# Transformer block: retention, cross-attention and mixture-of-experts feed-forward

A Trainium2 kernel in raw Bass, and a series of changes to it. Each change is traced through the code, then its result is given.

The kernel runs three stages in turn on one core, retention, cross-attention and a feed-forward with shared and routed experts, while the activations of all eight batches stay in `x_all`. Each engine has its own program, and within a stage explicit semaphores order the transfer of SBUF buffers and PSUM banks between them. In `cross_attention` a batch is a loop over four head groups and thirteen context chunks, in which scores, exponentials and value products alternate with listed work items for the next group and the next batch. The lists in `plans` fix one item order for PE and the vector engine, the items rotate over three PSUM banks, and `drained` counts the items that are finished. The sync engine reloads the single context buffer `ctxT` once a batch and passes split operands through `q_dram` and `k_dram`.

## The inputs

The reference program's inputs, by name, type and shape:

~~~text
x: float32 [8, 512, 256]
ctx_1024: float32 [8, 1601, 256]
L0_attn_past_kv: float32 [16, 16, 16]
L0_attn_W_qkv: float32 [256, 768]
L0_attn_gn_weight: float32 [16]
L0_attn_gn_bias: float32 [16]
L0_xattn_Wq: float32 [256, 256]
L0_xattn_bq: float32 [256]
L0_xattn_Wk: float32 [256, 256]
L0_xattn_bk: float32 [256]
L0_xattn_Wv: float32 [256, 256]
L0_xattn_bv: float32 [256]
L0_xattn_Wo: float32 [256, 256]
L0_xattn_bo: float32 [256]
L0_ffn_gate_w: float32 [8, 256]
L0_ffn_lb_bias: float32 [8]
L0_ffn_expert_gate_w: float32 [8, 128, 256]
L0_ffn_expert_up_w: float32 [8, 128, 256]
L0_ffn_expert_down_w: float32 [8, 256, 128]
L0_ffn_shared_gate_w: float32 [256, 256]
L0_ffn_shared_up_w: float32 [256, 256]
L0_ffn_shared_down_w: float32 [256, 256]
~~~

## The kernel

This version passes the check below. Parts that the changes do not touch are left out, as marked.

~~~python
from contextlib import ExitStack
import numpy as np
import concourse.bass as bass
from concourse import mybir
F32 = mybir.dt.float32
BF16 = mybir.dt.bfloat16
F32R = mybir.dt.float32r
ALU = mybir.AluOpType
ACT = mybir.ActivationFunctionType
AX = mybir.AxisListType
P = 128
B, T, D, H = 8, 512, 256, 16
HD = D // H
TT = T // P
KT = D // P
HT = P // HD
NT = B * TT
S = 1601
SC = -(-S // P)
EPS = 1e-5
def widths(total, step):
    return [min(step, total - i) for i in range(0, total, step)]
R_BANKS = 6
SPLIT_PASSES = ((1, 0), (0, 1), (0, 0))
Y_BANKS = (7, 6)
R_ITEMS = 36
R_LINKS = 19
def retention(nc, x_all, ln2, io):
    with ExitStack() as ctx:
        def sb(name, shape, dt=F32):
            return ctx.enter_context(nc.sbuf_tensor(name, shape, dt))
        def sem(name):
            return ctx.enter_context(nc.semaphore(name))
        ps = ctx.enter_context(nc.psum_tensor("r_ps", [P, 8, 512], F32))
# ... lines 35 to 85 left out
        NCONST = 10
        block = ctx.enter_context(nc.Block())
        @block.sync
        def _(sp):
            sp.dma_start(x_all[:, 0:TT, :], io["x"][0].rearrange("(n p) d -> p n d", p=P)).then_inc(x_loaded, 16)
            sp.dma_start(ident[:], io["ident"]).then_inc(ident_loaded, 16)
            sp.dma_start(wqkv[:], io["wqkv"].rearrange("(k p) n -> p k n", p=P)).then_inc(rw_loaded, 16)
# ... lines 93 to 101 left out
        def _(pe):
            def v_of(c, f):
                return vz[:, c, f * HT // 2:(f + 1) * HT // 2, 0:4:3, :]
# ... lines 105 to 114 left out
            def stats(b):
                pe.wait_ge(stats_ready, b + 1)
                pe.matmul(ps[:, R_BANKS, 0:2], meanw[:], rs2[:], start=True, stop=True).then_inc(stats_filled, 1)
# ... lines 118 to 130 left out
            def batch(b, last=False):
# ... lines 132 to 134 left out
                def bank():
                    if not (first and KT + k[0] < R_BANKS):
                        pe.wait_ge(drained, start + (k[0] - R_BANKS + 1))
                    k[0] += 1
                    return (KT + k[0] - 1) % R_BANKS
                pe.wait_ge(drained, start if first else start - 1)
                for part in range(2):
                    if part and not first:
# ... lines 143 to 216 left out
        @block.scalar
        def _(act):
            def root(n):
                act.wait_ge(var_ready, n)
                nc.scalar.activation(std[:], var[:], ACT.Sqrt).then_inc(std_ready, 1)
            def widen(b, f):
                act.wait_ge(drained, KT + b * R_ITEMS + (f + 1))
                for h in range(HT):
                    ins = nc.scalar.activation(qwide[:, f, h, :], qT[:, f, :], ACT.Copy, scale=headmask[:, h:h + 1])
                    ins.then_inc(q_wide, 1)
            act.wait_ge(rw_loaded, 16)
            nc.scalar.activation(w_parts[0][:], wqkv[:], ACT.Copy).then_inc(rw_rounded, 1)
            root(1)
            act.wait_ge(consts, 16 * NCONST)
            widen(0, 0)
            widen(0, 1)
# ... lines 233 to 246 left out
        def _(pool):
# ... lines 248 to 257 left out
            def group_norm(b):
                pool.wait_ge(affine_ready, b + 1)
                nc.gpsimd.tensor_tensor(pool_carrier[:], ga[:], gbm[:], ALU.add)
                for f in range(KT):
                    nc.gpsimd.tensor_scalar(y[:, f, :], rT[:, f, :], ga[:, f:f + 1], gbm[:, f:f + 1],
                                            ALU.mult, ALU.add).then_inc(y_ready, 1)
            decay_q(0)
            with pool.Fori(1, B) as b:
# ... lines 266 to 269 left out
        def _(dve):
            steps = [0]
            base = [0]
            def link(ins):
                steps[0] += 1
                ins.then_inc(link_r, 1)
                dve.wait_ge(link_r, base[0] + steps[0])
            def carry_wait():
                nc.vector.memset(carrier[:], 0.0)
            def row_moments(b):
# ... lines 280 to 285 left out
                link(ins)
                nc.vector.tensor_scalar(var[:], lmv[:, :, 1], EPS, None, ALU.add).then_inc(var_ready, 1)
            def normalise_moments(b):
                dve.wait_ge(x_loaded, b * 16 + 16)
                row_moments(b)
            def normalise(b, n):
                dve.wait_ge(std_ready, n)
                link(nc.vector.reciprocal(rstd[:], std[:]))
                for t in range(TT):
                    ins = nc.vector.tensor_scalar(xn[:, t, :], x_all[:, bass.ds(b * TT + t, 1), :].rearrange("p o d -> p (o d)"),
                                                  lmv[:, t, 0:1], rstd[:, t:t + 1], ALU.subtract, ALU.mult)
                ins.then_inc(xn_ready, 1)
            def second_moments(b):
                for half in range(2):
                    dve.wait_ge(y_filled, b * 2 + (half + 1))
                    xb = x_all[:, bass.ds(b * TT + 2 * half, 2), :]
                    nc.vector.tensor_tensor(xb, xb, ps[:, Y_BANKS[half], :].rearrange("p (t d) -> p t d", t=2),
                                            ALU.add).then_inc(x1_ready, 1)
                dve.wait_ge(x1_ready, b * 2 + 2)
                carry_wait()
                row_moments(b)
            def keep_second(b, n):
                out = ln2[:, bass.ts(b, TT), :]
                nc.vector.tensor_copy(out[:, :, 0], lmv[:, :, 0])
                dve.wait_ge(std_ready, n)
                link(nc.vector.reciprocal(out[:, :, 1], std[:]))
            def batch_moments(items):
# ... lines 313 to 316 left out
                nc.vector.scalar_tensor_tensor(out=rs2[:, 1:2], in0=rmv[:, 0:1], scalar=rmv[:, 0:1],
                                               in1=rmv[:, 1:2], op0=ALU.mult, op1=ALU.add).then_inc(stats_ready, 1)
            def batch_variance(b):
                dve.wait_ge(stats_filled, b + 1)
                link(nc.vector.tensor_copy(gs2[:], ps[:, R_BANKS, 0:2]))
                link(nc.vector.tensor_scalar(rmv[:, 0:1], gs2[:, 0:1], gs2[:, 0:1], None, ALU.mult))
                link(nc.vector.tensor_scalar(rmv[:, 1:2], gs2[:, 1:2], rmv[:, 0:1], EPS, ALU.subtract, ALU.add))
                nc.vector.tensor_copy(var[:], rmv[:, 1:2].broadcast_to([P, TT])).then_inc(var_ready, 1)
            def batch_affine(n):
                dve.wait_ge(std_ready, n)
                link(nc.vector.reciprocal(rstd[:], std[:]))
                link(nc.vector.tensor_scalar(ga[:], gw[:], rstd[:, 0:1], None, ALU.mult))
                link(nc.vector.tensor_scalar(gbm[:], ga[:], gs2[:, 0:1], None, ALU.mult))
                nc.vector.tensor_tensor(gbm[:], gb[:], gbm[:], ALU.subtract).then_inc(affine_ready, 1)
            def keep_xnT(f, o):
                link(nc.vector.tensor_copy(xnT[0][:, f, :], ps[:, o, :]))
                nc.vector.tensor_tensor(xnT[1][:, f, :], ps[:, o, :], xnT[0][:, f, :],
                                        ALU.subtract).then_inc(drained, 1)
            def batch(b, roots, first=False, last=False):
                k = [0]
                start = KT + b * R_ITEMS
                def item():
                    dve.wait_ge(filled, start + (k[0] + 1))
                    k[0] += 1
                    return (KT + k[0] - 1) % R_BANKS
# ... lines 342 to 362 left out
                def states(c):
                    for f in range(KT):
# ... lines 365 to 368 left out
                        else:
                            link(nc.vector.tensor_tensor(stmp[:], ps[:, o, 0:P], blockmask[:], ALU.mult))
                            nc.vector.scalar_tensor_tensor(out=state[:, c + 1, f, :], in0=state[:, c, f, :],
                                                           scalar=chunkdecay[:, f:f + 1], in1=stmp[:],
                                                           op0=ALU.mult, op1=ALU.add).then_inc(drained, 1)
                            dve.wait_ge(drained, start + k[0])
                def output(c):
                    o = item()
                    nc.vector.tensor_copy(rT[:, :, c * P:(c + 1) * P],
                                          ps[:, o, 0:D].rearrange("p (f t) -> p f t", f=KT))
                    nc.vector.bn_stats(rbst[:, c, :], ps[:, o, 0:D]).then_inc(drained, 1)
                scores(0)
                scores(1)
# ... lines 382 to 430 left out
G = 4
GH = H // G
KPARTS = [0, 1, 0, 2, 0, 1]
QPARTS = [0, 0, 1, 0, 2, 1]
NB = len(KPARTS)
XR = NB * HD
MR = 3
FULL = S // 512
TAIL = S - FULL * 512
W_BANKS = 3
COLS = [(i * 512, w) for i, w in enumerate(widths(S, 512))]
V_RUNS = [(0, 2), (2, 2), (4, 2), (6, 2), (8, 2), (10, 1), (11, 1), (12, 1)]
SPLITS = KT + KT * len(COLS)
K_CHUNKS = (1, 3, 6, 8)
V_CHUNKS = ((1, 12), (1, 12), (2, 12), (2, 12), (3, 1), (3, 3), (3, 6), (3, 8))
def next_group_items(g):
    out = []
    for j in range(GH):
        out += [("max", g, j, t, i) for t in range(TT) for i in range(FULL)] + [("tails", g, j)]
    return out
def projection_items():
    q = [("xnT", f) for f in range(KT)] + [("q", f) for f in range(KT)]
    k = [("k", f, i) for f in range(KT) for i in range(len(COLS))]
    v = [("v", i) for i in range(len(V_RUNS))]
    return q, k, v
def work_of(prev, following):
    plan = [[[] for _ in range(SC)] for _ in range(G)]
    q, k, v = projection_items()
    if prev:
        plan[0][1].append(("norm", G - 1))
        plan[0][3] += [("oT", 0), ("oT", 1)]
        plan[0][5].append(("wo", 0))
        plan[0][6].append(("wo", 1))
    if following:
        plan[0][7] += q[0:2]
        plan[0][10].append(q[2])
        plan[0][12].append(q[3])
        for n, item in enumerate(k):
            plan[1 + n // len(COLS)][K_CHUNKS[n % len(COLS)]].append(item)
        for item, (g, c) in zip(v, V_CHUNKS):
            plan[g][c].append(item)
    for g in range(1, G):
        plan[g][1].append(("norm", g - 1))
    for g in range(G):
        if g < G - 1 or following:
            todo = next_group_items((g + 1) % G)
            for c in range(SC - 2):
                m = 5 if c < 8 else 4
                plan[g][c] += todo[:m]
                todo = todo[m:]
            assert not todo
            plan[g][SC - 2].append(("shift", (g + 1) % G))
    return plan
def order(plan):
    return [item for group in plan for chunk in group for item in chunk]
def prologue_items():
    q, k, v = projection_items()
    return q + k + v + next_group_items(0) + [("shift", 0)]
N_PRO = len(prologue_items())
N_FIRST = len(order(work_of(False, True)))
N_MID = len(order(work_of(True, True)))
PREV = N_MID - N_FIRST
X_LINKS = 22
S_ITEMS = 2 * SC * G
def cross_attention(nc, x_all, ln2, io):
    assert N_MID % W_BANKS == 0
    with ExitStack() as ctx:
        def sb(name, shape, dt=F32):
            return ctx.enter_context(nc.sbuf_tensor(name, shape, dt))
        def sem(name):
            return ctx.enter_context(nc.semaphore(name))
        ps = ctx.enter_context(nc.psum_tensor("x_ps", [P, 8, 512], F32))
        PV, WORK = 4, 5
# ... lines 504 to 529 left out
        k_dram = nc.dram_tensor("k_parts", [B, KT, 3, P, S], BF16, kind="Internal").ap()
        q_dram = nc.dram_tensor("q_parts", [B, KT, 3, P, T], BF16, kind="Internal").ap()
# ... lines 532 to 542 left out
        NCONST = 9
        KQ = 16 * 2 * NB
        plans = {"first": work_of(False, True), "mid": work_of(True, True), "last": work_of(True, False)}
        def start_of(b):
            return N_PRO if isinstance(b, int) and b == 0 else b * N_MID + N_PRO - PREV
        def bank_of(b, n):
            return WORK + ((N_PRO if isinstance(b, int) and b == 0 else N_PRO - PREV) + n) % W_BANKS
        def position(kind, item):
            return order(plans[kind]).index(item)
# ... lines 552 to 561 left out
        def _(sp):
# ... lines 563 to 566 left out
            def load_ctx(b):
                sp.dma_start(ctxT[:], io["ctxT"][b].rearrange("(k p) c -> p k c", p=P)).then_inc(ctx_loaded, 16)
            def spill_q(b):
                sp.wait_ge(split_done, b * SPLITS + KT)
                sp.dma_start(q_dram[b].rearrange("k j p t -> p (k j) t"),
                             qp[:].rearrange("p k j t -> p (k j) t")).then_inc(q_spilled, 16)
            def spill_k(b, f):
                sp.wait_ge(split_done, b * SPLITS + KT + (f + 1) * len(COLS))
                sp.dma_start(k_dram[b, f].rearrange("j p t -> p j t"), kp[:, f]).then_inc(k_spilled[f], 16)
# ... lines 576 to 586 left out
            def attended(b, g):
                sp.wait_ge(s_filled, b * S_ITEMS + (g + 1) * 2 * SC)
            def load_shift(b, g, done):
                sp.wait_ge(drained, done)
                for j in range(GH):
                    sp.dma_start(qst[g][XR:XR + MR, j, :], mrows[j * MR:(j + 1) * MR, :]).then_inc(m_loaded, 16)
# ... lines 593 to 595 left out
            spill_q(0)
            for f in range(KT):
                spill_k(0, f)
                load_group(0, 2 * f)
                load_group(0, 2 * f + 1)
            load_shift(0, 0, N_PRO)
            def batch(b, kind):
                start = start_of(b)
                if kind != "last":
                    if kind == "first":
                        sp.wait_ge(drained, N_PRO)
                    else:
                        sp.wait_ge(drained, start - 1)
                    load_ctx(b + 1)
                if kind != "first":
                    attended(b - 1, G - 1)
                    load_group(b, G - 1)
                for g in range(G):
                    if kind != "last":
                        if g == 1:
                            spill_q(b + 1)
                            spill_k(b + 1, 0)
                        if g >= 1:
                            if g > 1:
                                attended(b, g - 1)
                            load_group(b + 1, g - 1)
                        if g == 2:
                            spill_k(b + 1, 1)
                    if g < G - 1 or kind != "last":
                        load_shift(b, (g + 1) % G, start + (position(kind, ("shift", (g + 1) % G)) + 1))
# ... lines 626 to 630 left out
        def _(pe):
# ... lines 632 to 696 left out
            def batch(b, kind):
                start = start_of(b)
                plan = plans[kind]
                k = [0]
                def values(g, q):
                    if q == 0:
                        if not (kind == "first" and g == 0):
                            pe.wait_ge(pv_evac, b * G + g)
                        pe.wait_ge(v_ready, b * 2 * G + 2 * (g + 1))
                    pe.wait_ge(exp_done, b * S_ITEMS + (g * 2 * SC + 2 * (q + 1)))
                    w = min(P, S - q * P)
                    for j in range(GH):
                        slot = (g * 2 * SC + 2 * q + j // 2) % 4
                        m = pe.matmul(ps[32 * j:32 * j + HD + 1, PV, :], vst[g][0:w, q, j, :],
                                      probs[0:w, slot, j % 2, :], start=q == 0, stop=q == SC - 1)
                    m.then_inc(pv_used, 1)
                def fill(g, items):
                    for item in items:
                        nxt = (g + 1) % G
                        if item == ("max", nxt, 0, 0, 0):
                            pe.wait_ge(kq_loaded[nxt], (b + (g == G - 1)) * KQ + KQ)
                        if item[0] == "shift":
                            pe.wait_ge(mparts_ready, b * G + (g + 2))
                        if item[0] == "norm":
                            pe.wait_ge(pv_evac, b * G + g)
                        pe.wait_ge(drained, start + (k[0] - W_BANKS + 1))
                        work(item, bank_of(b, k[0]), b, b + 1, lambda i: start + (position(kind, i) + 1))
                        k[0] += 1
                for g in range(G):
                    pe.wait_ge(m_loaded, b * 16 * GH * G + 16 * GH * (g + 1))
                    for c in range(SC):
                        w = min(P, S - c * P)
                        for pair in range(2):
                            n = g * 2 * SC + 2 * c + pair
                            if not (kind == "first" and n < 2):
                                pe.wait_ge(exp_done, b * S_ITEMS + (n - 1))
                            for h in range(2):
                                m = pe.matmul(ps[0:w, 2 * (n % 2) + h, :], kst[g][:, 2 * pair + h, c * P:c * P + w],
                                              qst[g][:, 2 * pair + h, :], start=True, stop=True)
                            m.then_inc(s_filled, 1)
                            fill(g, plan[g][c][0:2] if pair == 0 else plan[g][c][2:3])
                        if c:
                            values(g, c - 1)
                        fill(g, plan[g][c][3:])
                    values(g, SC - 1)
            batch(0, "first")
            with pe.Fori(1, B - 1) as b:
                batch(b, "mid")
            batch(B - 1, "last")
            n = start_of(B - 1) + len(order(plans["last"]))
            end = [("norm", G - 1), ("oT", 0), ("oT", 1), ("wo", 0), ("wo", 1)]
            pe.wait_ge(pv_evac, B * G)
            for i, item in enumerate(end):
                pe.wait_ge(drained, n + i - W_BANKS + 1)
                work(item, WORK + (n + i) % W_BANKS, B - 1, B, lambda it: n + end.index(it) + 1)
        @block.scalar
        def _(act):
            def batch(b, kind):
                for g in range(G):
                    for c in range(SC):
                        w = min(P, S - c * P)
                        for pair in range(2):
                            n = g * 2 * SC + 2 * c + pair
                            act.wait_ge(s_filled, b * S_ITEMS + (n + 1))
                            if not (kind == "first" and n // 2 < 2):
                                act.wait_ge(pv_used, b * (S_ITEMS // 2) + (n // 2 - 1))
                            nc.scalar.activation(probs[0:w, n % 4, :, :], ps[0:w, 2 * (n % 2):2 * (n % 2) + 2, :],
                                                 ACT.Exp, scale=HD ** -0.5).then_inc(exp_done, 1)
# ... lines 765 to 768 left out
        def _(pool):
# ... lines 770 to 780 left out
            def place_v(g):
                for rows, lo, hi in ((P, 0, SC - 1), (S - (SC - 1) * P, SC - 1, SC)):
                    cols = slice(g * GH * HD, (g + 1) * GH * HD)
                    nc.gpsimd.tensor_tensor(
                        vst[g][0:rows, lo:hi, :, 0:HD],
                        v_all[0:rows, lo:hi, cols].rearrange("p c (j d) -> p c j d", d=HD),
                        bv[0:rows, cols].rearrange("p (j d) -> p j d", d=HD).unsqueeze(1).broadcast_to(
                            [rows, hi - lo, GH, HD]), ALU.add).then_inc(v_ready, 1)
            pool.wait_ge(ones_set, 6)
            at0 = lambda i: prologue_items().index(i) + 1
# ... lines 791 to 793 left out
            def batch(b, kind):
                start = start_of(b)
                at = lambda i: start + (position(kind, i) + 1)
                if kind != "first":
                    pool.wait_ge(pv_used, b * (S_ITEMS // 2))
                    place_v(G - 1)
                if kind != "last":
                    splits(b + 1, at)
                    pool.wait_ge(drained, at(("v", len(V_RUNS) - 1)))
                    for g in range(G - 1):
                        pool.wait_ge(pv_used, b * (S_ITEMS // 2) + SC * (g + 1))
                        place_v(g)
            batch(0, "first")
# ... lines 807 to 812 left out
            def link(ins):
                steps[0] += 1
                ins.then_inc(link_x, 1)
                dve.wait_ge(link_x, base[0] + steps[0])
            def normalise(b):
                for t in range(TT):
                    row = bass.ds(b * TT + t, 1)
                    ins = nc.vector.tensor_scalar(
                        xn[:, t, :], x_all[:, row, :].rearrange("p o d -> p (o d)"),
                        ln2[:, row, 0:1].rearrange("p o d -> p (o d)"), ln2[:, row, 1:2].rearrange("p o d -> p (o d)"),
                        ALU.subtract, ALU.mult)
                ins.then_inc(xn_ready, 1)
            def first_part(o, dst, bias, n, b1, w):
                nc.vector.tensor_scalar(dst, o[:, 0:w], bias, None, ALU.add)
                if not (isinstance(b1, int) and b1 == 0 and n < 2):
                    dve.wait_ge(split_done, b1 * SPLITS + (n - 1))
                return nc.vector.tensor_scalar(rest[:, n % 2, 0:w], o[:, 0:w], bias, None, ALU.add)
# ... lines 830 to 902 left out
            def evacuate(groups):
                dve.wait_ge(pv_used, groups)
                return nc.vector.tensor_copy(ou[:], ps[:, PV, :]).then_inc(pv_evac, 1)
            def batch(b, kind):
                start = start_of(b)
                plan = plans[kind]
                k = 0
                for g in range(G):
                    if not (kind == "first" and g == 0):
                        evacuate(b * (S_ITEMS // 2) + g * SC)
                    for c in range(SC):
                        if g == 0 and c == 5 and kind != "last":
                            normalise(b + 1)
                        for item in plan[g][c]:
                            work(item, bank_of(b, k), b, b + 1, start + (k + 1), b * G + (g + 1))
                            k += 1
# ... lines 919 to 931 left out
E = 8
TOPK = 2
SH = 2
HID = E + SH
NG = NT // TT
UNCHOSEN = -1e30
LEAD = 2
SHARED = SH * NG
def feed_forward(nc, x_all, io, out):
    with ExitStack() as ctx:
        def sb(name, shape, dt=F32):
            return ctx.enter_context(nc.sbuf_tensor(name, shape, dt))
        def sem(name):
            return ctx.enter_context(nc.semaphore(name))
        def parts(name, shape):
            return [sb(name + part, shape, F32R) for part in ("_rounded", "_rest")]
        ps = ctx.enter_context(nc.psum_tensor("f_ps", [P, 8, 512], F32))
        GATE, UP, DOWN, MISC = 0, 2, 4, 6
# ... lines 950 to 975 left out
        wmean = sb("f_wmean", [P, 2 * E])
        off = sb("f_off", [P, NT, E], BF16)
        offT = sb("f_offT", [E, T], BF16)
        act_g = sb("f_act_g", [P, 2, T])
        hid_whole = sb("f_hid_whole", [P, 2, T])
        hid = parts("f_hid", [P, 2, T])
        consts, stored, link_f = sem("f_consts"), sem("f_stored"), sem("f_link")
        var_ready, std_ready, xn_ready = sem("f_var"), sem("f_std_ready"), sem("f_xn_ready")
        turned, xs_drained, xnT_rounded, xnT_split = sem("turned"), sem("xs_drained"), sem("xnT_rounded"), sem("xnT_split")
        logits_filled, logits_drained = sem("logits_filled"), sem("logits_drained")
        logits_ready, score_ready, sums_ready, off_ready = (sem("logits_ready"), sem("score_ready"),
                                                            sem("sums_ready"), sem("off_ready"))
        sums_filled, off_filled, off_turned = sem("sums_filled"), sem("off_filled"), sem("off_turned")
        ws_loaded, w_loaded, w_rounded, w_split = sem("ws_loaded"), sem("w_loaded"), sem("w_rounded"), sem("w_split")
        wd_scaled = sem("wd_scaled")
        gate_filled, up_filled, silu_done, hid_done = (sem("gate_filled"), sem("up_filled"), sem("silu_done"),
                                                       sem("hid_done"))
        hid_rounded, hid_split, hid_used = sem("hid_rounded"), sem("hid_split"), sem("hid_used")
        down_filled, down_drained = sem("down_filled"), sem("down_drained")
        NCONST = 6
        S_SPLITS = 3
        def shared_parts(part):
            return (wg[part][:, :, E * P:], wu[part][:, :, E * P:], wd[part][:, E:, :])
        def routed(w):
            return w[:, :, 0:E * P]
        block = ctx.enter_context(nc.Block())
        @block.sync
        def _(sp):
            sp.dma_start(ident[:], io["ident"]).then_inc(consts, 16)
            for n, name in enumerate(("wg", "wu")):
                sp.dma_start(raw_s[:, n], io[name][:, E * P:].rearrange("(k p) n -> p k n", p=P)).then_inc(ws_loaded, 16)
            sp.dma_start(raw_s[:, 2], io["wd"][E * P:].rearrange("(k p) n -> p k n", p=P)).then_inc(ws_loaded, 16)
            sp.dma_start(gate_w[:], io["gate_w"].rearrange("(k p) n -> p k n", p=P)).then_inc(consts, 16)
# ... lines 1009 to 1015 left out
            with sp.Fori(0, NG) as n:
                sp.wait_ge(down_drained, (NG + n) * 2 + 2)
                sp.dma_start(out[n].rearrange("(t p) d -> p t d", p=P), x_all[:, bass.ts(n, TT), :]).then_inc(stored, 16)
            sp.wait_ge(stored, 16 * NG)
        @block.tensor
        def _(pe):
            def product(out_, lhs, rhs, last=True):
# ... lines 1023 to 1026 left out
                return m
            def turn(n, first=False):
                pe.wait_ge(xn_ready, n + 1)
                if not first:
                    pe.wait_ge(logits_drained, n)
                for f in range(KT):
                    for t in range(TT):
                        m = pe.transpose(ps[:, MISC + f, t * P:(t + 1) * P], xn[:, t, f * P:(f + 1) * P], ident[:])
                    m.then_inc(turned, 1)
            def to_logits(n):
                pe.wait_ge(xs_drained, n * KT + KT)
                for t in range(TT):
                    for kk in range(KT):
                        m = pe.matmul(ps[:, MISC, t * E:(t + 1) * E], xs[:, kk, t * P:(t + 1) * P],
                                      gate_w[:, kk, :], start=kk == 0, stop=kk == KT - 1)
                m.then_inc(logits_filled, 1)
            def gate_up(n, j, number, buf, first=False):
                cols = bass.ts(n, T)
                if not first:
                    pe.wait_ge(silu_done, number - 1)
                m = product(ps[:, GATE + buf, :], lambda part, kk: wg[part][:, kk, j * P:(j + 1) * P],
                            lambda part, kk: xnT[part][:, kk, cols], j >= E)
                if j < E:
                    if j == 0:
                        pe.wait_ge(off_turned, n + 1)
                    m = pe.matmul(ps[:, GATE + buf, :], pickb[:, j * P:(j + 1) * P], offT[:], start=False, stop=True)
                m.then_inc(gate_filled, 1)
                if not first:
                    pe.wait_ge(hid_done, number - 1)
                product(ps[:, UP + buf, :], lambda part, kk: wu[part][:, kk, j * P:(j + 1) * P],
                        lambda part, kk: xnT[part][:, kk, cols]).then_inc(up_filled, 1)
            def down(j, number, buf, start, stop, group, first=False):
                pe.wait_ge(hid_split, number + 1)
                for t in range(TT):
                    if start and not first and t % 2 == 0:
                        pe.wait_ge(down_drained, group * 2 - 2 + (t // 2 + 1))
                    for n, (l, r) in enumerate(SPLIT_PASSES):
                        m = pe.matmul(ps[:, DOWN + t // 2, (t % 2) * D:(t % 2 + 1) * D],
                                      hid[l][:, buf, t * P:(t + 1) * P], wd[r][:, j, :],
                                      start=start and n == 0 and t % 2 == 0,
                                      stop=stop and n == len(SPLIT_PASSES) - 1 and t % 2 == 1, skip_group_check=True)
                    if stop and t == 1:
                        m.then_inc(down_filled, 1)
                m.then_inc(hid_used, 1)
            pe.wait_ge(consts, 16 * NCONST)
            turn(0, True)
            to_logits(0)
            turn(1)
            pe.wait_ge(w_split, S_SPLITS)
            pe.wait_ge(xnT_split, KT)
            gate_up(0, E, 0, 0, True)
            to_logits(1)
            gate_up(0, E + 1, 1, 1, True)
            down(E, 0, 0, True, False, 0, True)
            with pe.Fori(2, NG) as n:
                turn(n)
                pe.wait_ge(xnT_split, n * KT)
                gate_up(n - 1, E, n * SH - 2, 0)
                down(E + 1, n * SH - 3, 1, False, True, n - 2)
                to_logits(n)
                gate_up(n - 1, E + 1, n * SH - 1, 1)
                down(E, n * SH - 2, 0, True, False, n - 1)
            pe.wait_ge(xnT_split, NG * KT)
            gate_up(NG - 1, E, SHARED - 2, 0)
            down(E + 1, SHARED - 3, 1, False, True, NG - 2)
            gate_up(NG - 1, E + 1, SHARED - 1, 1)
            down(E, SHARED - 2, 0, True, False, NG - 1)
            down(E + 1, SHARED - 1, 1, False, True, NG - 1)
# ... lines 1095 to 1121 left out
        def _(act):
            def silu(number, buf, first=False):
                act.wait_ge(gate_filled, number + 1)
                if not first:
                    act.wait_ge(hid_done, number - 1)
                nc.scalar.activation(act_g[:, buf, :], ps[:, GATE + buf, :], ACT.Silu).then_inc(silu_done, 1)
            def round_hid(number, buf, first=False):
                act.wait_ge(hid_done, number + 1)
                if not first:
                    act.wait_ge(hid_used, number - 1)
                nc.scalar.activation(hid[0][:, buf, :], hid_whole[:, buf, :], ACT.Copy).then_inc(hid_rounded, 1)
            def round_xnT(n):
                for f in range(KT):
                    act.wait_ge(xs_drained, n * KT + (f + 1))
                    nc.scalar.activation(xnT[0][:, f, bass.ts(n, T)], xs[:, f, :], ACT.Copy).then_inc(xnT_rounded, 1)
            act.wait_ge(ws_loaded, 16 * S_SPLITS)
            for n, w in enumerate(shared_parts(0)):
                nc.scalar.activation(w, raw_s[:, n], ACT.Copy).then_inc(w_rounded, 1)
            act.wait_ge(var_ready, 1)
            nc.scalar.activation(std[:], mv[:, :, 1], ACT.Sqrt).then_inc(std_ready, 1)
            for n, w in enumerate((wg, wu)):
                act.wait_ge(w_loaded, 16 * (n + 1))
                nc.scalar.activation(routed(w[0]), raw[:], ACT.Copy).then_inc(w_rounded, 1)
                if n == 0:
                    round_xnT(0)
            round_xnT(1)
            for s in range(SH):
                silu(s, s, True)
                round_hid(s, s, True)
            with act.Fori(2, NG) as n:
                round_xnT(n)
                for s in range(SH):
                    silu(n * SH - SH + s, s)
                    round_hid(n * SH - SH + s, s)
            act.wait_ge(logits_ready, 1)
            nc.scalar.activation(score[:], logits[:], ACT.Sigmoid).then_inc(score_ready, 1)
            for s in range(SH):
                silu(SHARED - SH + s, s)
                round_hid(SHARED - SH + s, s)
            for e in range(LEAD):
                silu(SHARED + e, e % 2)
            act.wait_ge(wd_scaled, 1)
            nc.scalar.activation(wd[0][:, 0:E, :], raw_d, ACT.Copy).then_inc(w_rounded, 1)
            round_hid(SHARED, 0)
            for e in range(LEAD, E):
                silu(SHARED + e, e % 2)
                round_hid(SHARED + e - 1, (e - 1) % 2)
            with act.Fori(1, NG) as n:
                for e in range(E):
                    silu(SHARED + n * E + e, e % 2)
                    round_hid(SHARED + n * E + e - 1, (e - 1) % 2)
            round_hid(SHARED + NG * E - 1, 1)
        @block.gpsimd
        def _(pool):
            def rest_xnT(n):
                for f in range(KT):
                    pool.wait_ge(xnT_rounded, n * KT + (f + 1))
                    cols = bass.ts(n, T)
                    nc.gpsimd.tensor_tensor(xnT[1][:, f, cols], xs[:, f, :], xnT[0][:, f, cols],
                                            ALU.subtract).then_inc(xnT_split, 1)
            def rest_hid(number, buf):
                pool.wait_ge(hid_rounded, number + 1)
                nc.gpsimd.tensor_tensor(hid[1][:, buf, :], hid_whole[:, buf, :], hid[0][:, buf, :],
                                        ALU.subtract).then_inc(hid_split, 1)
            for n, (rounded, rest) in enumerate(zip(shared_parts(0), shared_parts(1))):
                pool.wait_ge(w_rounded, n + 1)
                nc.gpsimd.tensor_tensor(rest, raw_s[:, n], rounded, ALU.subtract).then_inc(w_split, 1)
            for n, w in enumerate((wg, wu)):
                pool.wait_ge(w_rounded, S_SPLITS + n + 1)
                nc.gpsimd.tensor_tensor(routed(w[1]), raw[:], routed(w[0]), ALU.subtract).then_inc(w_split, 1)
                if n == 0:
                    rest_xnT(0)
            rest_xnT(1)
            for s in range(SH):
                rest_hid(s, s)
            with pool.Fori(2, NG) as n:
                rest_xnT(n)
                for s in range(SH):
                    rest_hid(n * SH - SH + s, s)
            for s in range(SH):
                rest_hid(SHARED - SH + s, s)
            pool.wait_ge(w_rounded, S_SPLITS + 3)
            nc.gpsimd.tensor_tensor(wd[1][:, 0:E, :], raw_d, wd[0][:, 0:E, :], ALU.subtract).then_inc(w_split, 1)
            with pool.Fori(0, NG) as n:
                for e in range(E):
                    rest_hid(SHARED + n * E + e, e % 2)
        @block.vector
        def _(dve):
            steps = [0]
            def link(ins):
                steps[0] += 1
                ins.then_inc(link_f, 1)
                dve.wait_ge(link_f, steps[0])
            def normalise(n):
                for t in range(TT):
                    row = bass.ds(n * TT + t, 1)
                    ins = nc.vector.tensor_scalar(
                        xn[:, t, :], x_all[:, row, :].rearrange("p o d -> p (o d)"),
                        mv[:, row, 0:1].rearrange("p o d -> p (o d)"), rstd[:, row], ALU.subtract, ALU.mult)
                ins.then_inc(xn_ready, 1)
            def keep_xs(n, first=False):
                for f in range(KT):
                    dve.wait_ge(turned, n * KT + (f + 1))
                    if not first:
                        dve.wait_ge(xnT_split, n * KT + (f + 1 - KT))
                    nc.vector.tensor_copy(xs[:, f, :], ps[:, MISC + f, :]).then_inc(xs_drained, 1)
            def keep_logits(n):
                dve.wait_ge(logits_filled, n + 1)
                nc.vector.tensor_tensor(logits[:, bass.ts(n, TT), :],
                                        ps[:, MISC, 0:TT * E].rearrange("p (t e) -> p t e", t=TT),
                                        lb[:].unsqueeze(1).broadcast_to([P, TT, E]), ALU.add).then_inc(logits_drained, 1)
            def multiply(number, buf, first=False):
                dve.wait_ge(up_filled, number + 1)
                dve.wait_ge(silu_done, number + 1)
                if not first:
                    dve.wait_ge(hid_split, number - 1)
                nc.vector.tensor_tensor(hid_whole[:, buf, :], ps[:, UP + buf, :], act_g[:, buf, :],
                                        ALU.mult).then_inc(hid_done, 1)
            def add_down(n, group, last_number):
                for half in range(2):
                    if half == 0:
                        dve.wait_ge(down_filled, group + 1)
                    else:
                        dve.wait_ge(hid_used, last_number + 1)
                    xb = x_all[:, bass.ds(n * TT + 2 * half, 2), :]
                    nc.vector.tensor_tensor(xb, xb, ps[:, DOWN + half, :].rearrange("p (t d) -> p t d", t=2),
                                            ALU.add).then_inc(down_drained, 1)
            for t in range(NT):
                ins = nc.vector.bn_stats(bst[:, t, :], x_all[:, t, :])
            link(ins)
            for t in range(NT):
                ins = nc.vector.bn_aggr(mv[:, t, :], bst[:, t, :])
            link(ins)
            nc.vector.tensor_scalar(mv[:, :, 1], mv[:, :, 1], EPS, None, ALU.add).then_inc(var_ready, 1)
            dve.wait_ge(std_ready, 1)
            link(nc.vector.reciprocal(rstd[:], std[:]))
            normalise(0)
            dve.wait_ge(consts, 16 * NCONST)
            keep_xs(0, True)
            normalise(1)
            keep_logits(0)
            keep_xs(1)
            normalise(2)
            multiply(0, 0, True)
            keep_logits(1)
            multiply(1, 1, True)
            with dve.Fori(2, NG - 1) as n:
                keep_xs(n)
                normalise(n + 1)
                multiply(n * SH - 2, 0)
                add_down(n - 2, n - 2, n * SH - 3)
                keep_logits(n)
                multiply(n * SH - 1, 1)
            keep_xs(NG - 1)
            multiply(SHARED - SH - 2, 0)
            add_down(NG - 3, NG - 3, SHARED - SH - 3)
            keep_logits(NG - 1)
            multiply(SHARED - SH - 1, 1)
            dve.wait_ge(logits_drained, NG)
            nc.vector.memset(better[:], 0.0).then_inc(logits_ready, 1)
            multiply(SHARED - 2, 0)
            add_down(NG - 2, NG - 2, SHARED - 3)
            multiply(SHARED - 1, 1)
            dve.wait_ge(score_ready, 1)
            for j in range(E):
                sj = score[:, :, j:j + 1]
                link(nc.vector.tensor_tensor(cmp[:], sj.broadcast_to([P, NT, E]), score[:], ALU.is_gt))
                link(nc.vector.tensor_tensor(better[:], better[:], cmp[:], ALU.add))
                if j < E - 1:
# ... lines 1291 to 1294 left out
            link(nc.vector.tensor_scalar(chosen[:], better[:], TOPK - 0.5, None, ALU.is_lt))
            nc.vector.tensor_scalar(off[:], chosen[:], -UNCHOSEN, UNCHOSEN, ALU.mult, ALU.add).then_inc(off_ready, 1)
            link(nc.vector.tensor_tensor(cmp[:], score[:], chosen[:], ALU.mult))
            link(nc.vector.tensor_reduce(out=total[:], in_=cmp[:], axis=AX.X, op=ALU.add))
# ... lines 1299 to 1302 left out
            nc.vector.tensor_reduce(out=sums[:, E:2 * E], in_=chosen[:].rearrange("p n e -> p e n"), axis=AX.X,
                                    op=ALU.add).then_inc(sums_ready, 1)
            def keep_off(n):
                dve.wait_ge(off_filled, n + 1)
                nc.vector.tensor_copy(offT[:], ps[0:E, MISC, :]).then_inc(off_turned, 1)
# ... lines 1308 to 1326 left out
def build(nc, io, out, stage=3):
    with ExitStack() as ctx:
        x_all = ctx.enter_context(nc.sbuf_tensor("x_all", [P, NT, D], F32))
        ln2 = ctx.enter_context(nc.sbuf_tensor("ln2", [P, NT, 2], F32))
# ... lines 1331 to 1335 left out
        else:
            with nc.semaphore("dbg") as dbg, nc.Block() as block:
                @block.sync
                def _(sp):
                    sp.dma_start(out.rearrange("b (n p) d -> p (b n) d", p=P), x_all[:]).then_inc(dbg, 16)
                    sp.wait_ge(dbg, 16)
def shape_constants(bf16):
# ... lines 1343 to 1364 left out
STAGE = 3
def kernel(**inputs):
# ... lines 1367 to 1370 left out
    def rows(v):
        return np.broadcast_to(v[None, :], (P, v.shape[0]))
# ... lines 1373 to 1398 left out
    for name in arrays:
        arrays[name] = np.ascontiguousarray(arrays[name])
        io[name] = nc.dram_tensor("in_" + name, arrays[name].shape,
                                  mybir.dt.from_np(arrays[name].dtype), kind="ExternalInput").ap()
    out = nc.dram_tensor("out_0", (B, T, D), F32, kind="ExternalOutput").ap()
# ... lines 1404 to 1407 left out
~~~

## The check

Each version is built for the chip and then run in the instruction-level simulator with its race detector on. The run must end, and the outputs must be finite and agree with the reference within bounds. A version can fail by a data race (a PSUM bank conflict among them), a semaphore race, a deadlock, NaN or inf, wrong values, a read of memory that it has not written, or a refusal by the build. The simulator fills memory that was never written with NaN and refuses most reads of bytes that still belong to an earlier tile.

## Change 1, to the kernel above

~~~diff
--- before.py
+++ after.py
@@ -442,7 +442,7 @@
 V_RUNS = [(0, 2), (2, 2), (4, 2), (6, 2), (8, 2), (10, 1), (11, 1), (12, 1)]
 SPLITS = KT + KT * len(COLS)
 K_CHUNKS = (1, 3, 6, 8)
-V_CHUNKS = ((1, 12), (1, 12), (2, 12), (2, 12), (3, 1), (3, 3), (3, 6), (3, 8))
+V_CHUNKS = ((1, 11), (1, 12), (2, 11), (2, 12), (3, 1), (3, 4), (3, 7), (3, 11))
 def next_group_items(g):
     out = []
     for j in range(GH):
@@ -605,7 +605,7 @@
                     if kind == "first":
                         sp.wait_ge(drained, N_PRO)
                     else:
-                        sp.wait_ge(drained, start - 1)
+                        sp.wait_ge(drained, start)
                     load_ctx(b + 1)
                 if kind != "first":
                     attended(b - 1, G - 1)
@@ -734,10 +734,11 @@
                                 m = pe.matmul(ps[0:w, 2 * (n % 2) + h, :], kst[g][:, 2 * pair + h, c * P:c * P + w],
                                               qst[g][:, 2 * pair + h, :], start=True, stop=True)
                             m.then_inc(s_filled, 1)
-                            fill(g, plan[g][c][0:2] if pair == 0 else plan[g][c][2:3])
+                            if c != SC - 2:
+                                fill(g, plan[g][c][0:2] if pair == 0 else plan[g][c][2:3])
                         if c:
                             values(g, c - 1)
-                        fill(g, plan[g][c][3:])
+                        fill(g, plan[g][c] if c == SC - 2 else plan[g][c][3:])
                     values(g, SC - 1)
             batch(0, "first")
             with pe.Fori(1, B - 1) as b:
~~~

The change reassigns five v items in `V_CHUNKS`, makes the later `load_ctx` calls wait for `drained` at `start` instead of `start - 1`, and issues all listed work items of chunk `SC - 2` on PE after `values`. Two things are to be checked: whether `drained` can reach `start` without anything the sync engine issues after that wait, and whether PE's `fill` order still matches the order in which the vector engine takes items.

For later batches `start` is `b * N_MID + N_PRO - PREV`, or 240b + 68; eight entries in `V_CHUNKS` leave `N_MID` at 240. The v loop runs before `plan[g][SC - 2].append(("shift", (g + 1) % G))`, so chunk 11 of group 3 holds the last v item and then the shift for group 0, and chunk 12 is empty. That shift takes `drained` to `start`. At g = 3 of the preceding batch the sync engine already called `load_shift`, which waits for `position` + 1 of the same shift, the same count. The new wait finds it reached and needs nothing issued behind it.

The vector engine walks `for item in plan[g][c]`. In twelve chunks PE fills `[0:2]`, `[2:3]` and `[3:]`, which join to that list. In chunk 11 one `fill` issues the whole list after `values(g, 10)` and before chunk 12. Item k and `bank_of(b, k)` agree on both engines. `values(g, 10)` waits on `exp_done` of chunk 10, which no item of chunk 11 feeds.

Verdict: it passes the check.

Result: the version passed the check.

## Change 2, on top of change 1

~~~diff
--- before.py
+++ after.py
@@ -463,12 +463,12 @@
         plan[0][6].append(("wo", 1))
     if following:
         plan[0][7] += q[0:2]
-        plan[0][10].append(q[2])
-        plan[0][12].append(q[3])
+        late_q = [(0, 11), (0, 12)]
         for n, item in enumerate(k):
             plan[1 + n // len(COLS)][K_CHUNKS[n % len(COLS)]].append(item)
-        for item, (g, c) in zip(v, V_CHUNKS):
-            plan[g][c].append(item)
+        for item, (g, c) in zip(q[2:4] + v, late_q + list(V_CHUNKS)):
+            if c != SC - 2:
+                plan[g][c].append(item)
     for g in range(1, G):
         plan[g][1].append(("norm", g - 1))
     for g in range(G):
@@ -480,6 +480,10 @@
                 todo = todo[m:]
             assert not todo
             plan[g][SC - 2].append(("shift", (g + 1) % G))
+    if following:
+        for item, (g, c) in zip(q[2:4] + v, late_q + list(V_CHUNKS)):
+            if c == SC - 2:
+                plan[g][c].append(item)
     return plan
 def order(plan):
     return [item for group in plan for chunk in group for item in chunk]
@@ -605,7 +609,7 @@
                     if kind == "first":
                         sp.wait_ge(drained, N_PRO)
                     else:
-                        sp.wait_ge(drained, start)
+                        sp.wait_ge(drained, start - 1)
                     load_ctx(b + 1)
                 if kind != "first":
                     attended(b - 1, G - 1)
~~~

The change moves `q[2]` to chunk 11, places q and v items of chunk `SC - 2` behind its "shift" item, and sets the `load_ctx` wait to `start - 1`. Two things are to be checked: whether `q_dram` still receives both q items' parts before `load_group` reads them, and whether all matmuls reading `ctxT` have finished when `drained` reaches `start - 1`.

`spill_q(b + 1)` waits for `split_done` at (b + 1) * 10 + 2, the first `KT` = 2 of `SPLITS` = 10 per batch. The q items now stand in chunks 11 and 12 of group 0, and the first k item in chunk 1 of group 1. The q parts remain the first two splits, so that count covers both. At `g == 1` the sync engine still issues `spill_q` ahead of `load_group(b + 1, 0)`, and the diff touches neither body, so the ordering of the two is as it was. The first place holds.

In chunk 11 of group 3 the list is the shift for group 0, then the last v item, because the second placement loop runs after the shifts are appended. PE issues both in that order after `values(3, 10)`. In the first batch they are items 233 and 234, and with `N_PRO` = 73 they take `drained` to 307 and 308.

Batch 1 has `start` = 308, so the wait at `start - 1` can pass once the shift is drained and before the v item is. Nothing between that wait and `load_ctx(2)` covers the v item. Its matmuls may still read `ctxT` while the transfer writes it, which is a data race.

Verdict: it fails with a data race.

Result: the version failed with a data race.

~~~text
RaceCondition: Single-core race (core 0)
WRITE(x_ctxT) without proper synchronization with prior op READ(x_ctxT) which is PE instruction #2247, but this WRITE is only synchronized with PE instructions through #2246. The current op is SDMA packets on HWDGE queue of SP (qSPDynamicHW) engines 0,1,2,3,4,5,6,7,8,9,10,11,12,13,14,15 (#145 on engine 0).
Prior Instruction I-3468 :  PE Matmult wait:S[w_drained]>=305 out=[dt.float32@x_ps_set+3072:[[4096, 65], [1, 256]]] in=[dt.float32@x_wv_set:[[512, 128], [1, 256]], dt.float32@x_ctxT_set+1536:[[3202, 128], [1, 65]]] start_tensor_calc=True stop_tensor_calc=False tile_size=(128, 128) tile_position=(0, 0) 
[cut]
~~~

## Change 3, on top of change 1

~~~diff
--- before.py
+++ after.py
@@ -442,7 +442,7 @@
 V_RUNS = [(0, 2), (2, 2), (4, 2), (6, 2), (8, 2), (10, 1), (11, 1), (12, 1)]
 SPLITS = KT + KT * len(COLS)
 K_CHUNKS = (1, 3, 6, 8)
-V_CHUNKS = ((1, 11), (1, 12), (2, 11), (2, 12), (3, 1), (3, 4), (3, 7), (3, 11))
+V_CHUNKS = ((1, 12), (1, 12), (2, 12), (2, 12), (3, 1), (3, 3), (3, 6), (3, 8))
 def next_group_items(g):
     out = []
     for j in range(GH):
@@ -605,7 +605,7 @@
                     if kind == "first":
                         sp.wait_ge(drained, N_PRO)
                     else:
-                        sp.wait_ge(drained, start)
+                        sp.wait_ge(drained, start - 1)
                     load_ctx(b + 1)
                 if kind != "first":
                     attended(b - 1, G - 1)
~~~

The change restores the earlier `V_CHUNKS` and the `start - 1` wait before `load_ctx`, and keeps chunk `SC - 2` filled after `values`. Two things are to be checked: whether the last v item lies within the first `start - 1` counts of `drained`, so that `ctxT` is free, and whether PE can pass `values(g, SC - 3)` without anything that depends on the "shift" item issued after it.

With `(3, 8)` as the last entry of `V_CHUNKS`, the final v item is appended to chunk 8 of group 3 ahead of that chunk's four "max" or "tails" items. Chunks 9 and 10 add four each and chunk 11 adds the shift for group 0, so thirteen items follow it. The shift takes `drained` to `start` of the next batch, and the v item is drained at `start` - 13. The k items lie in groups 1 and 2, earlier still. A wait at `start - 1` therefore covers every item that uses `ctxT`.

`values(g, 10)` waits for `exp_done` at `b * S_ITEMS` + 26g + 22, the exponentials through chunk 10. The last of these needs the scores of chunk 10 and `pv_used` at 13g + 9 within the batch, which is `values(g, 8)`, issued in chunk 9. The score matmuls of chunk 11 wait only for `exp_done` of chunk 10. None of these waits names `drained`, `mparts_ready` or `m_loaded`. PE passes `values`, issues the shift, and only after chunk 12 asks for the next group's `m_loaded`, so no circle forms.

Verdict: it passes the check.

Result: the version passed the check.

## Change 4, on top of change 3

~~~diff
--- before.py
+++ after.py
@@ -463,12 +463,12 @@
         plan[0][6].append(("wo", 1))
     if following:
         plan[0][7] += q[0:2]
-        plan[0][10].append(q[2])
-        plan[0][12].append(q[3])
+        late_q = [(0, 11), (0, 12)]
         for n, item in enumerate(k):
             plan[1 + n // len(COLS)][K_CHUNKS[n % len(COLS)]].append(item)
-        for item, (g, c) in zip(v, V_CHUNKS):
-            plan[g][c].append(item)
+        for item, (g, c) in zip(q[2:4] + v, late_q + list(V_CHUNKS)):
+            if c != SC - 2:
+                plan[g][c].append(item)
     for g in range(1, G):
         plan[g][1].append(("norm", g - 1))
     for g in range(G):
@@ -480,6 +480,10 @@
                 todo = todo[m:]
             assert not todo
             plan[g][SC - 2].append(("shift", (g + 1) % G))
+    if following:
+        for item, (g, c) in zip(q[2:4] + v, late_q + list(V_CHUNKS)):
+            if c == SC - 2:
+                plan[g][c].append(item)
     return plan
 def order(plan):
     return [item for group in plan for chunk in group for item in chunk]
@@ -605,7 +609,7 @@
                     if kind == "first":
                         sp.wait_ge(drained, N_PRO)
                     else:
-                        sp.wait_ge(drained, start - 1)
+                        sp.wait_ge(drained, start)
                     load_ctx(b + 1)
                 if kind != "first":
                     attended(b - 1, G - 1)
~~~

The change moves `q[2]` to chunk 11 behind that chunk's "shift" item, adds the same placement rule for v items, and makes `load_ctx` wait for `drained` at `start`. Two things are to be checked: whether `spill_q` and the `splits` waits still follow both q items at their new positions, and whether `drained` reaches `start` without needing a transfer queued behind that wait.

`late_q` gives `(0, 11)` and `(0, 12)`, and no entry of `V_CHUNKS` has c = 11, so only `q[2]` goes behind a shift. In the "mid" plan the shift of group 0's chunk 11 is item 59, `q[2]` is 60 and `q[3]` is 61; the first k item is 67. `splits(b + 1, at)` receives `at`, which is `start + (position(kind, i) + 1)` on the same lists, so it names `start` + 61 and `start` + 62. `spill_q(b + 1)` counts `split_done` to (b + 1) * 10 + 2, the q parts, ahead of any k part. PE issues both q items in group 0, and what the sync engine loads at `g == 1` is first waited for by PE at the start of group 2. Both waits follow their items.

Chunk 11 of group 3 holds only the shift for group 0, and chunk 12 is empty, so that shift takes `drained` to `start`. The `load_shift` at g = 3 of the preceding batch waits for `position` + 1 of this very item, the same count. The sync engine arrives with `drained` at `start` already, and no later transfer is needed.

Verdict: it passes the check.

Result: the version passed the check.

## Change 5, on top of change 1

~~~diff
--- before.py
+++ after.py
@@ -994,6 +994,7 @@
         hid_rounded, hid_split, hid_used = sem("hid_rounded"), sem("hid_split"), sem("hid_used")
         down_filled, down_drained = sem("down_filled"), sem("down_drained")
         NCONST = 6
+        ROOTS = (slice(0, TT), slice(TT, NT))
         S_SPLITS = 3
         def shared_parts(part):
             return (wg[part][:, :, E * P:], wu[part][:, :, E * P:], wd[part][:, E:, :])
@@ -1072,12 +1073,12 @@
             pe.wait_ge(consts, 16 * NCONST)
             turn(0, True)
             to_logits(0)
-            turn(1)
             pe.wait_ge(w_split, S_SPLITS)
             pe.wait_ge(xnT_split, KT)
             gate_up(0, E, 0, 0, True)
+            turn(1)
+            gate_up(0, E + 1, 1, 1, True)
             to_logits(1)
-            gate_up(0, E + 1, 1, 1, True)
             down(E, 0, 0, True, False, 0, True)
             with pe.Fori(2, NG) as n:
                 turn(n)
@@ -1138,17 +1139,20 @@
             act.wait_ge(ws_loaded, 16 * S_SPLITS)
             for n, w in enumerate(shared_parts(0)):
                 nc.scalar.activation(w, raw_s[:, n], ACT.Copy).then_inc(w_rounded, 1)
-            act.wait_ge(var_ready, 1)
-            nc.scalar.activation(std[:], mv[:, :, 1], ACT.Sqrt).then_inc(std_ready, 1)
+            for n, tiles in enumerate(ROOTS):
+                act.wait_ge(var_ready, n + 1)
+                nc.scalar.activation(std[:, tiles], mv[:, tiles, 1], ACT.Sqrt).then_inc(std_ready, 1)
+                if n == 0:
+                    round_xnT(0)
             for n, w in enumerate((wg, wu)):
                 act.wait_ge(w_loaded, 16 * (n + 1))
                 nc.scalar.activation(routed(w[0]), raw[:], ACT.Copy).then_inc(w_rounded, 1)
                 if n == 0:
-                    round_xnT(0)
-            round_xnT(1)
-            for s in range(SH):
-                silu(s, s, True)
-                round_hid(s, s, True)
+                    silu(0, 0, True)
+                    round_hid(0, 0, True)
+                    round_xnT(1)
+                    silu(1, 1, True)
+                    round_hid(1, 1, True)
             with act.Fori(2, NG) as n:
                 round_xnT(n)
                 for s in range(SH):
@@ -1187,14 +1191,14 @@
             for n, (rounded, rest) in enumerate(zip(shared_parts(0), shared_parts(1))):
                 pool.wait_ge(w_rounded, n + 1)
                 nc.gpsimd.tensor_tensor(rest, raw_s[:, n], rounded, ALU.subtract).then_inc(w_split, 1)
+            rest_xnT(0)
             for n, w in enumerate((wg, wu)):
                 pool.wait_ge(w_rounded, S_SPLITS + n + 1)
                 nc.gpsimd.tensor_tensor(routed(w[1]), raw[:], routed(w[0]), ALU.subtract).then_inc(w_split, 1)
                 if n == 0:
-                    rest_xnT(0)
-            rest_xnT(1)
-            for s in range(SH):
-                rest_hid(s, s)
+                    rest_hid(0, 0)
+                    rest_xnT(1)
+                    rest_hid(1, 1)
             with pool.Fori(2, NG) as n:
                 rest_xnT(n)
                 for s in range(SH):
@@ -1247,25 +1251,28 @@
                     xb = x_all[:, bass.ds(n * TT + 2 * half, 2), :]
                     nc.vector.tensor_tensor(xb, xb, ps[:, DOWN + half, :].rearrange("p (t d) -> p t d", t=2),
                                             ALU.add).then_inc(down_drained, 1)
-            for t in range(NT):
-                ins = nc.vector.bn_stats(bst[:, t, :], x_all[:, t, :])
-            link(ins)
-            for t in range(NT):
-                ins = nc.vector.bn_aggr(mv[:, t, :], bst[:, t, :])
-            link(ins)
-            nc.vector.tensor_scalar(mv[:, :, 1], mv[:, :, 1], EPS, None, ALU.add).then_inc(var_ready, 1)
-            dve.wait_ge(std_ready, 1)
-            link(nc.vector.reciprocal(rstd[:], std[:]))
+            def moments(n, tiles):
+                for t in range(tiles.start, tiles.stop):
+                    ins = nc.vector.bn_stats(bst[:, t, :], x_all[:, t, :])
+                link(ins)
+                for t in range(tiles.start, tiles.stop):
+                    ins = nc.vector.bn_aggr(mv[:, t, :], bst[:, t, :])
+                link(ins)
+                nc.vector.tensor_scalar(mv[:, tiles, 1], mv[:, tiles, 1], EPS, None, ALU.add).then_inc(var_ready, 1)
+                dve.wait_ge(std_ready, n)
+                link(nc.vector.reciprocal(rstd[:, tiles], std[:, tiles]))
+            moments(1, ROOTS[0])
             normalise(0)
             dve.wait_ge(consts, 16 * NCONST)
             keep_xs(0, True)
+            moments(2, ROOTS[1])
             normalise(1)
             keep_logits(0)
+            multiply(0, 0, True)
             keep_xs(1)
             normalise(2)
-            multiply(0, 0, True)
+            multiply(1, 1, True)
             keep_logits(1)
-            multiply(1, 1, True)
             with dve.Fori(2, NG - 1) as n:
                 keep_xs(n)
                 normalise(n + 1)
~~~

The change splits `feed_forward`'s opening moments and square roots into two tile ranges, and reorders the first two groups' work on four engines. Two things are to be checked: whether the waits among `turn(1)`, `keep_xs(1)`, `round_xnT(1)`, `silu`, `multiply` and `rest_hid` form no cycle, and whether each range of `mv`, `std` and `rstd` is complete, under its `var_ready` or `std_ready` count, before it is read.

On PE `turn(1)` waits for `xn_ready` 2 and `logits_drained` 1, which `normalise(1)` and `keep_logits(0)` give before `multiply(0, 0, True)`. That multiply needs `up_filled` 1 and `silu_done` 1, from the `gate_up` ahead of `turn(1)` and from `silu(0, 0, True)`. `keep_xs(1)` needs `turned` 4 and `xnT_split` 2, the latter from `rest_xnT(0)`. Its `xs_drained` 4 frees `round_xnT(1)` and `to_logits(1)`. The second `gate_up` has no wait, so `silu(1, 1, True)`, `multiply(1, 1, True)` and `rest_hid(1, 1)` follow. Every wait points to work already reachable; there is no cycle.

`ROOTS` covers tiles 0 to 3 and 4 to 31. `moments` links `bst` and `mv` before `var_ready`; the scalar engine waits for `n + 1` and takes the root of that same slice. `std_ready` at n precedes the reciprocal, and `link` completes `rstd`. `normalise(0)` reads rows 0 to 3; `moments(2, ROOTS[1])` precedes `normalise(1)`, which starts at row 4. `round_xnT(0)`, between the roots, needs `xs_drained` 2, given before `moments(2, ROOTS[1])`. Each range is complete before its reads.

Verdict: it passes the check.

Result: the version passed the check.
